# A change to a kernel

A Trainium2 kernel in Tile for eight cores. Each change is traced through the code before it is run; then its result is given, and at the end why.

## The inputs

From the reference program:

~~~python
kernel_name = 'mk_perceiver_d1_seqx_r4_73dd31'
~~~

The reference program's inputs, by name, type and shape, before any split over the cores:

~~~text
x: bfloat16 [1, 128, 512]
ctx_2048: bfloat16 [1, 12544, 512]
mask_BxS2_ff1: bfloat16 [1, 12544]
L0_xattn_Wq: bfloat16 [512, 512]
L0_xattn_bq: bfloat16 [512]
L0_xattn_Wk: bfloat16 [512, 512]
L0_xattn_bk: bfloat16 [512]
L0_xattn_Wv: bfloat16 [512, 512]
L0_xattn_bv: bfloat16 [512]
L0_xattn_Wqf: bfloat16 [64, 32]
L0_xattn_Wkf: bfloat16 [64, 32]
L0_xattn_Wo: bfloat16 [512, 512]
L0_xattn_bo: bfloat16 [512]
L0_attn_w_qkv: bfloat16 [1536, 512]
L0_attn_w_swiglu: bfloat16 [4096, 512]
L0_attn_w_out: bfloat16 [512, 2048]
L0_ffn_w_router: bfloat16 [2, 512]
L0_ffn_w_fc: bfloat16 [2, 2048, 512]
L0_ffn_w_proj: bfloat16 [2, 512, 2048]
~~~

## The kernel

This version passes the check below.

~~~python
from contextlib import ExitStack
import concourse.bass as bass
from concourse import mybir
from concourse.masks import make_identity, make_upper_triangular
AF = mybir.ActivationFunctionType
OP = mybir.AluOpType
BF = mybir.dt.bfloat16
F32 = mybir.dt.float32
GROUPS = [list(range(8))]
CORES = ("core_a", "core_b", "hbm")
NTOK = 1568
UNITS = (160, 256, 256, 256, 256, 256, 128)
REM = 32
EPS_LN = 1e-5
EPS_RMS = 1.1920929e-07
def input_shard_spec():
    return {
        "x": (None, CORES, None),
        "ctx_2048": (None, CORES, None),
        "mask_BxS2_ff1": (None, CORES),
        "L0_xattn_Wq": (CORES, None),
        "L0_xattn_bq": (CORES,),
        "L0_xattn_bv": (CORES,),
        "L0_attn_w_out": (None, CORES),
        "L0_ffn_w_fc": (None, CORES, None),
        "L0_ffn_w_proj": (None, None, CORES),
    }
def kernel(tc, ins, outs):
    nc = tc.nc
    x_in = ins["x"][0]
    ctx = ins["ctx_2048"][0]
    mask = ins["mask_BxS2_ff1"]
    with (
        tc.sbuf_pool(name="sb", bufs=1) as sb,
        tc.psum_pool(name="ps", bufs=1) as ps,
        nc.allow_non_contiguous_dma(reason="small vectors"),
        nc.allow_low_precision(reason="zeros and ones"),
        ExitStack() as stack,
    ):
        def bank(tag, shape, dt=F32):
            return ps.tile(shape, dt, tag=tag, name=tag)
        idb = sb.tile([128, 128], BF, name="idb")
        make_identity(nc, idb[:])
        rows = sb.tile([32, 128], BF, name="rows")
        nc.gpsimd.memset(rows[:], 0.0)
        def load_blocks(dst, src, engines=None):
            for i in range(4):
                eng = nc.sync if engines is None else engines[i % len(engines)]
                eng.dma_start(
                    out=dst[32 * i:32 * i + 32],
                    in_=src[:, 128 * i:128 * i + 128].rearrange("(j b) e -> b j e", b=32),
                )
        def blocks_T(dst, X):
            nc.vector.transpose(
                dst.rearrange("p c (j b) -> p j c b", b=32),
                X.rearrange("p j (a c) -> p j c a", c=4),
            )
        def col4(ap, c):
            return ap.rearrange("p (j c) -> p c j", c=4)[:, c]
        starts = [sum(UNITS[:u]) for u in range(len(UNITS))]
        xg = [sb.tile([128, n // 32, 128], BF, name=f"xg{u}") for u, n in enumerate(UNITS)]
        ct = [sb.tile([128, 4, n], BF, name=f"ct{u}") for u, n in enumerate(UNITS)]
        def load_ctx(u, engines=None):
            load_blocks(xg[u], ctx[starts[u]:starts[u] + UNITS[u]], engines)
        nfull = (NTOK - REM) // 128
        nc.scalar.dma_start(out=rows[0:4, :], in_=ins["L0_xattn_bk"][:].rearrange("(m p) -> m p", p=128))
        nc.scalar.dma_start(out=rows[5:5 + nfull, :], in_=mask[0, REM:NTOK].rearrange("(t p) -> t p", p=128))
        nc.scalar.dma_start(
            out=rows[4:5, :].rearrange("o (r a) -> o r a", r=4),
            in_=mask[0:1, 0:REM].rearrange("o (r a) -> o r a", r=1).to_broadcast([1, 4, REM]),
        )
        wk_n = sb.tile([128, 4, 512], BF, name="wk_n")
        wv_n = sb.tile([128, 4, 512], BF, name="wv_n")
        def load_nat(eng, dst, src, m0, m1):
            eng.dma_start(out=dst[:, m0:m1], in_=src[128 * m0:128 * m1].rearrange("(m p) e -> p m e", p=128))
        load_nat(nc.sync, wk_n, ins["L0_xattn_Wk"], 0, 1)
        load_nat(nc.sync, wk_n, ins["L0_xattn_Wk"], 1, 2)
        load_nat(nc.sync, wk_n, ins["L0_xattn_Wk"], 2, 4)
        load_ctx(0, (nc.scalar, nc.sync))
        load_nat(nc.sync, wv_n, ins["L0_xattn_Wv"], 0, 2)
        load_nat(nc.sync, wv_n, ins["L0_xattn_Wv"], 2, 4)
        load_ctx(1)
        wkf_n = sb.tile([64, 4, 32], BF, name="wkf_n")
        wqf_n = sb.tile([64, 2, 32], BF, name="wqf_n")
        nc.gpsimd.dma_start(out=wkf_n[:, 0], in_=ins["L0_xattn_Wkf"][:, :])
        nc.gpsimd.dma_start(out=wqf_n[:, 0], in_=ins["L0_xattn_Wqf"][:, :])
        x_own = sb.tile([16, 512], BF, name="x_own")
        nc.gpsimd.dma_start(out=x_own[:], in_=x_in[:, :])
        va = sb.tile([128, 1 + nfull, 16, 33], BF, name="va")
        nc.gpsimd.memset(va[:, 0, :, 32], 0.0)
        ones = sb.tile([128, 128], BF, name="ones")
        nc.gpsimd.memset(ones[:], 1.0 / 512.0)
        def const_col(val, name):
            t = sb.tile([128, 1], F32, name=name)
            nc.gpsimd.memset(t[:], val)
            return t
        eps_ln = const_col(EPS_LN, "eps_ln")
        eps_lr = const_col(EPS_RMS * EPS_LN, "eps_lr")
        eps_rm = const_col(EPS_RMS, "eps_rm")
        eps_y = const_col(1e-6, "eps_y")
        kvs = sb.tile([128, 8, 66], BF, name="kvs")
        nc.gpsimd.memset(kvs[:], 0.0)
        bq_c = sb.tile([64, 1], BF, name="bq_c")
        nc.gpsimd.dma_start(out=bq_c[:], in_=ins["L0_xattn_bq"][:].rearrange("(p o) -> p o", o=1))
        bv_b = sb.tile([128, 64], BF, name="bv_b")
        nc.gpsimd.dma_start(
            out=bv_b[:], in_=ins["L0_xattn_bv"][:].rearrange("(o f) -> o f", o=1).to_broadcast([128, 64])
        )
        bo_c = sb.tile([128, 4], BF, name="bo_c")
        nc.gpsimd.dma_start(out=bo_c[:], in_=ins["L0_xattn_bo"][:].rearrange("(p c) -> p c", c=4))
        rt_n = sb.tile([2, 512], BF, name="rt_n")
        nc.gpsimd.dma_start(out=rt_n[:], in_=ins["L0_ffn_w_router"][:, :])
        wq_x = sb.tile([128, 2, 128], BF, name="wq_x")
        load_ctx(2)
        load_blocks(wq_x, ins["L0_xattn_Wq"])
        load_ctx(3)
        wo_x = sb.tile([128, 16, 128], BF, name="wo_x")
        load_blocks(wo_x, ins["L0_xattn_Wo"])
        load_ctx(4)
        load_ctx(5)
        load_ctx(6)
        pid = nc.sync.partition_id()
        qkv_x = sb.tile([128, 6, 128], BF, name="qkv_x")
        for t in range(3):
            load_blocks(qkv_x[:, 2 * t:2 * t + 2], ins["L0_attn_w_qkv"][bass.ds(pid * 64 + 512 * t, 64)])
        sw_x = sb.tile([128, 16, 128], BF, name="sw_x")
        for t in range(2):
            load_blocks(sw_x[:, 8 * t:8 * t + 8], ins["L0_attn_w_swiglu"][bass.ds(pid * 256 + 2048 * t, 256)])
        wout_n = sb.tile([128, 4, 256], BF, name="wout_n")
        nc.sync.dma_start(out=wout_n[:], in_=ins["L0_attn_w_out"][:, :].rearrange("(m p) h -> p m h", p=128))
        fc_x = sb.tile([128, 16, 128], BF, name="fc_x")
        for e in range(2):
            load_blocks(fc_x[:, 8 * e:8 * e + 8], ins["L0_ffn_w_fc"][e])
        pj_n = sb.tile([128, 2, 4, 256], BF, name="pj_n")
        for e in range(2):
            nc.sync.dma_start(
                out=pj_n[:, e], in_=ins["L0_ffn_w_proj"][e].rearrange("(m p) h -> p m h", p=128)
            )
        def exchange(dst, src, **pattern):
            with tc.collective(replica_groups=GROUPS, shared_outs=[dst], sems=1) as cc:
                (recv,) = cc.sems
                inc = cc.remote_dma_broadcast_einops(dst, src, remote_sem=recv, **pattern)
                cc.wait_inc(recv, inc, acquire=[dst])
        def bc4(ap):
            return ap.rearrange("p (o t) -> p o t", o=1).to_broadcast([128, 4, 16])
        stack.enter_context(tc.manual_schedule(engines={
            mybir.EngineType.PE, mybir.EngineType.Activation, mybir.EngineType.DVE}))
        nc.scalar.preload_act_table_set("natural_log_exp_and_others")
        wkT = sb.tile([128, 4, 512], BF, name="wkT")
        wvT = sb.tile([128, 4, 512], BF, name="wvT")
        wkfT = sb.tile([128, 64], BF, name="wkfT")
        wqfT = sb.tile([64, 64], BF, name="wqfT")
        cols = sb.tile([128, 32], F32, name="cols")
        def proj_T(dst, nat, m, tag, copy):
            t = bank(tag, [128, 4, 128], BF)
            for c in range(4):
                nc.tensor.transpose(t[:, c], col4(nat[:, m], c), idb[:])
            copy(dst[:, :, 128 * m:128 * m + 128], t[:])
        proj_T(wkT, wk_n, 0, "kp0", nc.vector.tensor_copy)
        proj_T(wkT, wk_n, 1, "kp1", nc.scalar.copy)
        proj_T(wkT, wk_n, 2, "kp2", nc.vector.tensor_copy)
        proj_T(wkT, wk_n, 3, "kp3", nc.scalar.copy)
        t = bank("tp", [128, 4, 128], BF)
        nc.tensor.transpose(t[:, 2, 0:32], rows[:], idb[0:32, 0:32])
        blocks_T(ct[0], xg[0])
        nc.vector.tensor_copy(cols[:], t[:, 2, 0:32])
        nc.gpsimd.tensor_copy(va[0:REM, 0, :, 32], cols[0:REM, 4:5].to_broadcast([REM, 16]))
        for k in range(1, 1 + nfull):
            nc.gpsimd.tensor_copy(va[:, k, :, 32], cols[:, 4 + k:5 + k].to_broadcast([128, 16]))
        for m in range(3):
            nc.gpsimd.tensor_copy(wkf_n[:, 1 + m], wkf_n[:, 0])
        nc.gpsimd.tensor_copy(wqf_n[:, 1], wqf_n[:, 0])
        idf = sb.tile([128, 128], F32, name="idf")
        make_identity(nc, idf[:])
        tri = sb.tile([128, 128], BF, name="tri")
        make_upper_triangular(nc, tri[:], 1.0, True)
        kt = [sb.tile([128, 4, 256], BF, name=f"kt{s}") for s in range(2)]
        kp = [sb.tile([128, 2, 16, 64], BF, name=f"kp{s}") for s in range(2)]
        state = {"first": True}
        kv_bank = {}
        def emit_K(u, half):
            n, ktT = UNITS[u], kt[u % 2]
            p = bank("kt", [128, 2, 256])
            for mm in range(2):
                m = 2 * half + mm
                for c in range(4):
                    nc.tensor.matmul(p[:, mm, :n], wkT[:, c, 128 * m:128 * m + 128], ct[u][:, c, :n],
                                     start=(c == 0), stop=(c == 3))
            for mm in range(2):
                m = 2 * half + mm
                if u == 0:
                    nc.scalar.activation(ktT[:, m, 128:256], p[:, mm, REM:n], AF.Identity, bias=cols[:, m:m + 1])
                    nc.scalar.activation(
                        ktT[:, m, 0:128].rearrange("p (r a) -> p r a", r=4),
                        p[:, mm, 0:REM].rearrange("p (r a) -> p r a", r=1).to_broadcast([128, 4, REM]),
                        AF.Identity, bias=cols[:, m:m + 1])
                else:
                    nc.scalar.activation(ktT[:, m, :n], p[:, mm, :n], AF.Identity, bias=cols[:, m:m + 1])
        def tile_of(u, i):
            return 2 * u + i
        def emit_V(u, i):
            k = tile_of(u, i)
            p = bank("v", [128, 512])
            for c in range(4):
                if k == 0:
                    nc.tensor.matmul(p[32 * c:32 * c + 32], ct[u][:, c, 0:REM], wvT[:, c], start=True, stop=True)
                else:
                    t0 = REM + 128 * (k - 1) - starts[u]
                    nc.tensor.matmul(p[:], ct[u][:, c, t0:t0 + 128], wvT[:, c], start=(c == 0), stop=(c == 3))
            nc.vector.tensor_scalar(va[:, k, :, 0:32], p[:].rearrange("p (h d) -> p h d", d=32),
                                    cols[:, 4 + k:5 + k], None, OP.mult)
        def emit_kp(u, split):
            nt = (UNITS[u] + 127) // 128
            ktT, kpT = kt[u % 2], kp[u % 2]
            pb = [bank(f"kp{i}", [128, 2, 4, 64]) for i in range(4)]
            for t in range(nt):
                for m in range(4):
                    for i in range(4):
                        nc.tensor.matmul(pb[i][:, t, m], ktT[32 * i:32 * i + 32, m, 128 * t:128 * t + 128],
                                         wkfT[32 * i:32 * i + 32, :], start=True, stop=True)
            for i in range(4):
                o = kpT[:].rearrange("p t (m i) f -> p t m i f", i=4)[:, 0:nt, :, i]
                if split and i % 2:
                    nc.vector.tensor_scalar(o, pb[i][:, 0:nt], 0.0, None, OP.max)
                else:
                    nc.scalar.activation(o, pb[i][:, 0:nt], AF.Relu)
        def emit_kv(u):
            nt, kpT = (UNITS[u] + 127) // 128, kp[u % 2]
            for t in range(nt):
                k = tile_of(u, t)
                for h in range(16):
                    r, odd = h // 2, h % 2
                    nc.tensor.matmul(kv_bank[0][64 * odd:64 * odd + 64, r], kpT[:, t, h], va[:, k, h],
                                     start=state["first"] and r == 0, stop=u == len(UNITS) - 1,
                                     skip_group_check=True)
                state["first"] = False
        xT = sb.tile([128, 4, 16], F32, name="xT")
        xb = sb.tile([128, 4, 16], F32, name="xb")
        def norm_a(xT, name):
            x16 = sb.tile([128, 4, 16], BF, name=name + "_x16")
            nc.vector.tensor_copy(x16[:], xT)
            return x16
        def norm_b(xT, x16, name):
            st = bank("tp", [128, 16])
            for c in range(4):
                nc.tensor.matmul(st[:], ones[:], x16[:, c], start=(c == 0), stop=(c == 3))
            xc = sb.tile([128, 4, 16], F32, name=name + "_xc")
            nc.vector.tensor_tensor(xc[:], xT, bc4(st[:]), OP.subtract)
            xq = sb.tile([128, 4, 16], BF, name=name + "_xq")
            nc.scalar.activation(xq[:], xc[:], AF.Square)
            return xc, xq
        def norm_c(xc, xq, name, scale, eps, residual=None):
            vr = bank("tp", [128, 16])
            for c in range(4):
                nc.tensor.matmul(vr[:], ones[:], xq[:, c], start=(c == 0), stop=(c == 3))
            rs = sb.tile([128, 16], F32, name=name + "_rs")
            nc.scalar.activation(rs[:], vr[:], AF.Ln, scale=scale, bias=eps[:])
            nc.scalar.activation(rs[:], rs[:], AF.Exp, scale=-0.5)
            xn = sb.tile([128, 4, 16], BF, name=name + "_xn")
            nc.vector.tensor_tensor(xn[:], xc[:], bc4(rs[:]), OP.mult)
            if residual is None:
                return xn
            v2 = sb.tile([128, 16], F32, name=name + "_v2")
            nc.scalar.activation(v2[:], vr[:], AF.Ln, bias=eps_ln[:])
            nc.scalar.activation(v2[:], v2[:], AF.Exp, scale=-0.5)
            xr = sb.tile([128, 4, 16], F32, name=name + "_xr")
            nc.gpsimd.tensor_tensor(xr[:], xc[:], bc4(v2[:]), OP.mult)
            nc.gpsimd.tensor_tensor(xr[:], xr[:], residual, OP.add)
            return xn, xr
        wqT = sb.tile([128, 4, 64], BF, name="wqT")
        woT = sb.tile([128, 4, 512], BF, name="woT")
        qkvT = sb.tile([128, 4, 192], BF, name="qkvT")
        swT = sb.tile([128, 4, 512], BF, name="swT")
        fcT = sb.tile([128, 4, 512], BF, name="fcT")
        xn0a = sb.tile([128, 4, 128], BF, name="xn0a")
        bqf = sb.tile([64, 1], F32, name="bqf")
        bvf = sb.tile([128, 2, 32], F32, name="bvf")
        qT = sb.tile([64, 128], BF, name="qT")
        qpT = sb.tile([128, 128], BF, name="qpT")
        sel = sb.tile([128, 16], BF, name="sel")
        q = {}
        def task_x():
            t = bank("tp", [128, 5, 64], BF)
            for c in range(4):
                nc.tensor.transpose(t[:, c, 0:16], col4(x_own[:], c), idb[0:16, 0:16])
            nc.tensor.transpose(t[0:64, 4], wqf_n[:].rearrange("p r d -> p (r d)"), idb[0:64, 0:64])
            nc.vector.tensor_copy(xT[:], t[:, 0:4, 0:16])
            nc.vector.tensor_copy(wqfT[:], t[0:64, 4])
            nc.vector.tensor_copy(bqf[:], bq_c[:])
            nc.vector.tensor_copy(bvf[:].rearrange("p a b -> p (a b)"), bv_b[:])
            nc.vector.tensor_tensor(xb[:], xT[:], bo_c[:].rearrange("p (c o) -> p c o", o=1).to_broadcast([128, 4, 16]), OP.add)
            q["x16"] = norm_a(xT[:], "n0")
            nc.vector.tensor_reduce(sel[:], idb[:].rearrange("p (r t) -> p t r", t=16), mybir.AxisListType.X, OP.add)
        def task_n1():
            q["xc"] = norm_b(xT[:], q["x16"], "n0")
        def task_n2():
            xn0 = norm_c(*q["xc"], "n0", 1.0, eps_ln)
            exchange(xn0a[:], xn0[:], repeat="R p c t -> S p c (R t)")
        def task_q():
            pq = bank("tp", [64, 128])
            for c in range(4):
                nc.tensor.matmul(pq[:], wqT[:, c], xn0a[:, c], start=(c == 0), stop=(c == 3))
            nc.scalar.activation(qT[:], pq[:], AF.Identity, bias=bqf[:])
        def task_qf():
            pqf = bank("tp", [128, 128])
            for h in range(2):
                nc.tensor.matmul(pqf[64 * h:64 * h + 64], wqfT[32 * h:32 * h + 32], qT[32 * h:32 * h + 32], start=True, stop=True)
            nc.scalar.activation(qpT[:], pqf[:], AF.Relu)
        side = {
            1: [task_x],
            2: [task_n1, lambda: blocks_T(wqT, wq_x)],
            3: [task_n2, lambda: blocks_T(woT[:, :, 0:256], wo_x[:, 0:8])],
            4: [lambda: blocks_T(woT[:, :, 256:512], wo_x[:, 8:16]), lambda: blocks_T(qkvT, qkv_x),
                lambda: nc.gpsimd.tensor_scalar(qkvT[:, :, 0:64], qkvT[:, :, 0:64], -1.0, None, OP.mult)],
            5: [task_q, lambda: blocks_T(swT[:, :, 0:256], sw_x[:, 0:8])],
            6: [task_qf, lambda: blocks_T(swT[:, :, 256:512], sw_x[:, 8:16])],
        }
        last = len(UNITS) - 1
        for u, n in enumerate(UNITS):
            if u == 0:
                proj_T(wvT, wv_n, 0, "kv", nc.vector.tensor_copy)
                proj_T(wvT, wv_n, 1, "kp0", nc.vector.tensor_copy)
                emit_K(u, 0)
                proj_T(wvT, wv_n, 2, "kp1", nc.vector.tensor_copy)
                proj_T(wvT, wv_n, 3, "kp2", nc.vector.tensor_copy)
                t = bank("kp3", [128, 64], BF)
                nc.tensor.transpose(t[:], wkf_n[:].rearrange("p r d -> p (r d)"), idb[0:64, 0:64])
                nc.vector.tensor_copy(wkfT[:], t[:])
                kv_bank[0] = bank("kv", [128, 8, 33])
                emit_K(u, 1)
                emit_V(u, 0)
                blocks_T(ct[1], xg[1])
                emit_V(u, 1)
                emit_kp(u, False)
                continue
            emit_K(u, 0)
            emit_V(u, 0)
            if u < last:
                blocks_T(ct[u + 1], xg[u + 1])
            emit_K(u, 1)
            emit_kv(u - 1)
            emit_kp(u, u == last)
            if n == 256:
                emit_V(u, 1)
            for task in side.get(u, ()):
                task()
        emit_kv(last)
        kvp = kv_bank[0]
        nc.vector.tensor_copy(kvs[0:64, :, 0:33], kvp[0:64])
        nc.scalar.copy(kvs[64:128, :, 33:66], kvp[64:128])
        kvr = sb.tile([128, 8, 66], BF, name="kvr")
        exchange(kvr[:], kvs[:], rearrange="R p S f -> S p R f")
        woutT = sb.tile([128, 2, 512], BF, name="woutT")
        pjT = sb.tile([128, 2, 2, 512], BF, name="pjT")
        rtT = sb.tile([128, 4, 2], BF, name="rtT")
        def fill_T(dst, blk, tag, copy):
            t = bank(tag, [128, 4, 128], BF)
            for m in range(4):
                nc.tensor.transpose(t[:, m], blk(m), idb[:])
            copy(dst.rearrange("p (m o) -> p m o", m=4), t[:])
        fill_T(woutT[:, 0], lambda m: wout_n[:, m, 0:128], "kp0", lambda o, i: nc.vector.tensor_scalar(o, i, 0.5, None, OP.mult))
        fill_T(woutT[:, 1], lambda m: wout_n[:, m, 128:256], "kp1", lambda o, i: nc.scalar.mul(o, i, 0.5))
        t = bank("kp2", [128, 4, 2], BF)
        for c in range(4):
            nc.tensor.transpose(t[:, c], col4(rt_n[:], c), idb[0:2, 0:2])
        nc.vector.tensor_copy(rtT[:, :, 1:2], t[:, :, 1:2])
        nc.vector.tensor_scalar(rtT[:, :, 0:1], t[:, :, 0:1], -1.0, None, OP.mult)
        po = bank("kt", [128, 2, 33])
        for r in range(8):
            nc.tensor.matmul(po[:], qpT[:], kvr[:, r], start=(r == 0), stop=(r == 7))
        rin = sb.tile([128, 2, 1], F32, name="rin")
        o1 = sb.tile([128, 2, 32], F32, name="o1")
        o2 = sb.tile([128, 2, 32], BF, name="o2")
        nc.vector.tensor_scalar(rin[:], po[:, :, 32:33], 1e-8, None, OP.add)
        for h in range(2):
            nc.vector.scalar_tensor_tensor(o1[:, h], bvf[:, h], po[:, h, 32:33], po[:, h, 0:32], OP.mult, OP.add)
        nc.vector.reciprocal(rin[:], rin[:])
        nc.vector.tensor_tensor(o2[:], o1[:], rin[:].to_broadcast([128, 2, 32]), OP.mult)
        pt = bank("v", [64, 128], BF)
        nc.tensor.transpose(pt[:], o2[:].rearrange("p a b -> p (a b)"), idb[:])
        oT = sb.tile([64, 128], BF, name="oT")
        nc.vector.tensor_copy(oT[:], pt[:])
        oTr = sb.tile([128, 4, 16], BF, name="oTr")
        exchange(oTr[:], oT[:], rearrange="R (p c) (S t) -> S (R p) c t", sizes={"c": 4, "p": 16, "t": 16})
        for hc in range(2):
            fill_T(pjT[:, 0, hc], lambda m: pj_n[:, 0, m, 128 * hc:128 * hc + 128], f"kp{hc}",
                   nc.vector.tensor_copy if hc else nc.scalar.copy)
        blocks_T(fcT[:, :, 0:128], fc_x[:, 0:4])
        py = bank("kt", [128, 4, 16])
        for m in range(4):
            for k in range(4):
                nc.tensor.matmul(py[:, m], col4(woT[:, k], m), oTr[:, k], start=(k == 0), stop=(k == 3))
        x16 = sb.tile([128, 4, 16], BF, name="x16")
        nc.vector.tensor_tensor(x16[:], py[:], xb[:], OP.add)
        x1 = sb.tile([128, 4, 16], F32, name="x1")
        nc.vector.tensor_tensor(x1[:], py[:], xb[:], OP.add)
        xc, xq = norm_b(x1[:], x16, "n1")
        xn1, xr1 = norm_c(xc, xq, "n1", 1.0 + EPS_RMS, eps_lr, x1[:])
        xn1a = sb.tile([128, 4, 128], BF, name="xn1a")
        exchange(xn1a[:], xn1[:], repeat="R p c t -> S p c (R t)")
        for hc in range(2):
            fill_T(pjT[:, 1, hc], lambda m: pj_n[:, 1, m, 128 * hc:128 * hc + 128], f"kp{hc}",
                   nc.vector.tensor_copy if hc else nc.scalar.copy)
        pqkv = bank("v", [128, 3, 64])
        for c in range(4):
            nc.tensor.matmul(pqkv[:].rearrange("p s d -> p (s d)"), xn1a[:, c], qkvT[:, c], start=(c == 0), stop=(c == 3))
        ss = sb.tile([128, 2], F32, name="ss")
        junk = sb.tile([128, 2, 64], F32, name="junk")
        for s in range(2):
            nc.scalar.activation(junk[:, s], pqkv[:, s], AF.Square, accum_out=ss[:, s:s + 1])
        ssa = sb.tile([128, 8, 2], F32, name="ssa")
        exchange(ssa[:], ss[:], repeat="R p f -> S p R f")
        blocks_T(fcT[:, :, 128:256], fc_x[:, 4:8])
        rq = sb.tile([128, 2], F32, name="rq")
        nc.vector.tensor_reduce(rq[:], ssa[:].rearrange("p r s -> p s r"), mybir.AxisListType.X, OP.add)
        nc.scalar.activation(rq[:], rq[:], AF.Ln, scale=1.0 / 512.0, bias=eps_rm[:])
        nc.scalar.activation(rq[:], rq[:], AF.Exp, scale=-0.5)
        wb = sb.tile([128, 2, 64], BF, name="wb")
        nc.scalar.activation(wb[:, 1], pqkv[:, 1], AF.Exp, scale=rq[:, 1:2])
        nc.vector.tensor_tensor(wb[:, 0], pqkv[:, 2], wb[:, 1], OP.mult)
        eq = sb.tile([128, 64], F32, name="eq")
        nc.scalar.activation(eq[:], pqkv[:, 0], AF.Exp, scale=rq[:, 0:1])
        nc.scalar.activation(eq[:], eq[:], AF.Ln, bias=1.0)
        pc = bank("kt", [64, 2, 128])
        for s in (1, 0):
            nc.tensor.matmul(pc[:, s], wb[:, s], tri[:], start=True, stop=True)
        pe_ = bank("tp", [64, 128])
        nc.tensor.transpose(pe_[:], eq[:], idf[:])
        dn = sb.tile([64, 128], F32, name="dn")
        nc.scalar.activation(dn[:], pc[:, 1], AF.Ln, bias=eps_y[0:64])
        nc.vector.tensor_tensor(dn[:], pe_[:], dn[:], OP.add)
        nc.scalar.activation(dn[:], dn[:], AF.Exp, scale=-1.0)
        yT = sb.tile([64, 128], BF, name="yT")
        nc.vector.tensor_tensor(yT[:], pc[:, 0], dn[:], OP.mult)
        yTa = sb.tile([128, 4, 128], BF, name="yTa")
        exchange(yTa[:], yT[:], repeat="R (p c) t -> S (R p) c t", sizes={"c": 4, "p": 16})
        nc.scalar.preload_act_table(AF.Tanh)
        blocks_T(fcT[:, :, 256:384], fc_x[:, 8:12])
        pg = bank("kp0", [128, 2, 128])
        pu = bank("kp1", [128, 2, 128])
        for s, pp in ((1, pg), (0, pu)):
            for hc in range(2):
                for k in range(4):
                    nc.tensor.matmul(pp[:, hc], swT[:, k, 256 * s + 128 * hc:256 * s + 128 * hc + 128], yTa[:, k],
                                     start=(k == 0), stop=(k == 3))
        ge = sb.tile([128, 2, 128], F32, name="ge")
        nc.scalar.activation(ge[:], pg[:], AF.Tanh, scale=0.5)
        nc.scalar.preload_act_table_set("natural_log_exp_and_others")
        gs = sb.tile([128, 2, 128], F32, name="gs")
        nc.vector.scalar_tensor_tensor(gs[:], ge[:], 1.0, pg[:], OP.add, OP.mult)
        hT = sb.tile([128, 2, 128], BF, name="hT")
        nc.vector.tensor_tensor(hT[:], pu[:], gs[:], OP.mult)
        pz = bank("kp2", [128, 4, 128])
        for m in range(4):
            for hc in range(2):
                nc.tensor.matmul(pz[:, m], col4(woutT[:, hc], m), hT[:, hc], start=(hc == 0), stop=(hc == 1))
        zs = sb.tile([128, 8, 4, 16], BF, name="zs")
        zv = zs[:].rearrange("p s m t -> p m s t")
        nc.vector.tensor_copy(zv[:, 0:2], pz[:, 0:2].rearrange("p m (s t) -> p m s t", t=16))
        nc.scalar.copy(zv[:, 2:4], pz[:, 2:4].rearrange("p m (s t) -> p m s t", t=16))
        zr = sb.tile([128, 8, 64], BF, name="zr")
        exchange(zr[:], zs[:].rearrange("p s m t -> p s (m t)"), rearrange="R p S f -> S p R f")
        blocks_T(fcT[:, :, 384:512], fc_x[:, 12:16])
        pzs = bank("kt", [128, 4, 16])
        for r in range(8):
            nc.tensor.matmul(pzs[:].rearrange("p c t -> p (c t)"), idb[:], zr[:, r], start=(r == 0), stop=(r == 7))
        x26 = sb.tile([128, 4, 16], BF, name="x26")
        nc.vector.tensor_tensor(x26[:], pzs[:], xr1[:], OP.add)
        x2 = sb.tile([128, 4, 16], F32, name="x2")
        nc.vector.tensor_tensor(x2[:], pzs[:], xr1[:], OP.add)
        xc, xq = norm_b(x2[:], x26, "n2")
        xn2 = norm_c(xc, xq, "n2", 1.0, eps_ln)
        xn2a = sb.tile([128, 4, 128], BF, name="xn2a")
        exchange(xn2a[:], xn2[:], repeat="R p c t -> S p c (R t)")
        pout = bank("v", [16, 512])
        for c in range(4):
            nc.tensor.matmul(col4(pout[:], c), x2[:, c], idf[:], start=(c == 0), stop=False, skip_group_check=True)
        pf = [bank("kp0", [128, 2, 128]), bank("kp1", [128, 2, 128])]
        prt = bank("tp", [128, 1])
        aT = sb.tile([128, 2, 2, 128], BF, name="aT")
        lT = sb.tile([128, 2, 2, 128], BF, name="lT")
        lw = sb.tile([128, 2, 2, 128], BF, name="lw")
        for e in range(2):
            for hc in range(2):
                for k in range(4):
                    nc.tensor.matmul(pf[e][:, hc], fcT[:, k, 256 * e + 128 * hc:256 * e + 128 * hc + 128], xn2a[:, k],
                                     start=(k == 0), stop=(k == 3))
            if e == 0:
                for c in range(4):
                    for s in range(2):
                        nc.tensor.matmul(prt[:], xn2a[:, c], rtT[:, c, s:s + 1], start=(c + s == 0), stop=(c + s == 4))
            nc.scalar.activation(lT[:, e], pf[e][:], AF.Square)
            nc.vector.tensor_scalar(lw[:, e], pf[e][:], 0.0, 0.25, OP.is_ge, OP.max)
            nc.vector.tensor_tensor(aT[:, e], lT[:, e], lw[:, e], OP.mult)
        dl = sb.tile([128, 1], F32, name="dl")
        ad = sb.tile([128, 1], F32, name="ad")
        gt = sb.tile([128, 2], F32, name="gt")
        nc.vector.tensor_copy(dl[:], prt[:])
        nc.scalar.activation(ad[:], dl[:], AF.Abs)
        nc.scalar.activation(ad[:], ad[:], AF.Exp, scale=-1.0)
        nc.vector.tensor_scalar(ad[:], ad[:], 1.0, None, OP.add)
        nc.vector.reciprocal(ad[:], ad[:])
        nc.vector.tensor_scalar(gt[:, 0:1], dl[:], 0.0, ad[:], OP.is_le, OP.mult)
        nc.vector.tensor_scalar(gt[:, 1:2], dl[:], 0.0, ad[:], OP.is_gt, OP.mult)
        pp = [bank("kp2", [128, 512]), bank("kp3", [128, 512])]
        for e in range(2):
            for hc in range(2):
                nc.tensor.matmul(pp[e][:], aT[:, e, hc], pjT[:, e, hc], start=(hc == 0), stop=(hc == 1))
        f0 = sb.tile([128, 512], F32, name="f0")
        nc.scalar.activation(f0[:], pp[0][:], AF.Copy, scale=gt[:, 0:1])
        fs = sb.tile([128, 512], BF, name="fs")
        nc.vector.scalar_tensor_tensor(fs[:], pp[1][:], gt[:, 1:2], f0[:], OP.mult, OP.add)
        fr = sb.tile([128, 512], BF, name="fr")
        exchange(fr[:], fs[:], rearrange="R (S t) f -> S (R t) f")
        nc.tensor.matmul(pout[:], sel[:], fr[:], start=False, stop=True, skip_group_check=True)
        ob = sb.tile([16, 512], BF, name="ob")
        nc.vector.tensor_copy(ob[:, 0:256], pout[:, 0:256])
        nc.scalar.copy(ob[:, 256:512], pout[:, 256:512])
        oa = sb.tile([128, 512], BF, name="oa")
        exchange(oa[:], ob[:], repeat="R t f -> S (R t) f")
        nc.sync.dma_start(out=outs[0][0], in_=oa[:])
~~~

## The check

Each version is built for the chip and then run in the instruction-level simulator with its race detector on. The run must end, and the outputs must be finite and agree with the reference within bounds. A version can fail by a data race, a semaphore race, a deadlock, NaN or inf, wrong values, a read of memory that it has not written, or a refusal by the build. The simulator fills memory that was never written with NaN and refuses most reads of bytes that still belong to an earlier tile. Tile gives a tile its slot at its first write; tiles of one tag take their slots in the order in which the code first writes them, while other ready work may be reordered; a deadlock over slots is found when the kernel is built.

## Change 1, to the kernel above

~~~diff
--- before.py
+++ after.py
@@ -43,29 +43,29 @@
         make_identity(nc, idb[:])
         rows = sb.tile([32, 128], BF, name="rows")
         nc.gpsimd.memset(rows[:], 0.0)
-        def load_blocks(dst, src, engines=None):
+        def load_blocks(dst, src):
             for i in range(4):
-                eng = nc.sync if engines is None else engines[i % len(engines)]
-                eng.dma_start(
+                nc.sync.dma_start(
                     out=dst[32 * i:32 * i + 32],
                     in_=src[:, 128 * i:128 * i + 128].rearrange("(j b) e -> b j e", b=32),
                 )
-        def blocks_T(dst, X):
+        def blocks_T(dst, X, j0=0, j1=None):
+            j1 = X.shape[1] if j1 is None else j1
             nc.vector.transpose(
-                dst.rearrange("p c (j b) -> p j c b", b=32),
-                X.rearrange("p j (a c) -> p j c a", c=4),
+                dst.rearrange("p c (j b) -> p j c b", b=32)[:, j0:j1],
+                X.rearrange("p j (a c) -> p j c a", c=4)[:, j0:j1],
             )
         def col4(ap, c):
             return ap.rearrange("p (j c) -> p c j", c=4)[:, c]
         starts = [sum(UNITS[:u]) for u in range(len(UNITS))]
         xg = [sb.tile([128, n // 32, 128], BF, name=f"xg{u}") for u, n in enumerate(UNITS)]
         ct = [sb.tile([128, 4, n], BF, name=f"ct{u}") for u, n in enumerate(UNITS)]
-        def load_ctx(u, engines=None):
-            load_blocks(xg[u], ctx[starts[u]:starts[u] + UNITS[u]], engines)
+        def load_ctx(u):
+            load_blocks(xg[u][:], ctx[starts[u]:starts[u] + UNITS[u]])
         nfull = (NTOK - REM) // 128
-        nc.scalar.dma_start(out=rows[0:4, :], in_=ins["L0_xattn_bk"][:].rearrange("(m p) -> m p", p=128))
-        nc.scalar.dma_start(out=rows[5:5 + nfull, :], in_=mask[0, REM:NTOK].rearrange("(t p) -> t p", p=128))
-        nc.scalar.dma_start(
+        nc.gpsimd.dma_start(out=rows[0:4, :], in_=ins["L0_xattn_bk"][:].rearrange("(m p) -> m p", p=128))
+        nc.gpsimd.dma_start(out=rows[5:5 + nfull, :], in_=mask[0, REM:NTOK].rearrange("(t p) -> t p", p=128))
+        nc.gpsimd.dma_start(
             out=rows[4:5, :].rearrange("o (r a) -> o r a", r=4),
             in_=mask[0:1, 0:REM].rearrange("o (r a) -> o r a", r=1).to_broadcast([1, 4, REM]),
         )
@@ -73,10 +73,9 @@
         wv_n = sb.tile([128, 4, 512], BF, name="wv_n")
         def load_nat(eng, dst, src, m0, m1):
             eng.dma_start(out=dst[:, m0:m1], in_=src[128 * m0:128 * m1].rearrange("(m p) e -> p m e", p=128))
-        load_nat(nc.sync, wk_n, ins["L0_xattn_Wk"], 0, 1)
-        load_nat(nc.sync, wk_n, ins["L0_xattn_Wk"], 1, 2)
+        load_nat(nc.sync, wk_n, ins["L0_xattn_Wk"], 0, 2)
+        load_ctx(0)
         load_nat(nc.sync, wk_n, ins["L0_xattn_Wk"], 2, 4)
-        load_ctx(0, (nc.scalar, nc.sync))
         load_nat(nc.sync, wv_n, ins["L0_xattn_Wv"], 0, 2)
         load_nat(nc.sync, wv_n, ins["L0_xattn_Wv"], 2, 4)
         load_ctx(1)
@@ -112,25 +111,25 @@
         nc.gpsimd.dma_start(out=rt_n[:], in_=ins["L0_ffn_w_router"][:, :])
         wq_x = sb.tile([128, 2, 128], BF, name="wq_x")
         load_ctx(2)
-        load_blocks(wq_x, ins["L0_xattn_Wq"])
+        load_blocks(wq_x[:], ins["L0_xattn_Wq"])
         load_ctx(3)
         wo_x = sb.tile([128, 16, 128], BF, name="wo_x")
-        load_blocks(wo_x, ins["L0_xattn_Wo"])
+        load_blocks(wo_x[:], ins["L0_xattn_Wo"])
         load_ctx(4)
         load_ctx(5)
         load_ctx(6)
         pid = nc.sync.partition_id()
-        qkv_x = sb.tile([128, 6, 128], BF, name="qkv_x")
+        qkv_x = [sb.tile([128, 2, 128], BF, name=f"qkv_x{t}") for t in range(3)]
         for t in range(3):
-            load_blocks(qkv_x[:, 2 * t:2 * t + 2], ins["L0_attn_w_qkv"][bass.ds(pid * 64 + 512 * t, 64)])
-        sw_x = sb.tile([128, 16, 128], BF, name="sw_x")
+            load_blocks(qkv_x[t][:], ins["L0_attn_w_qkv"][bass.ds(pid * 64 + 512 * t, 64)])
+        sw_x = [sb.tile([128, 8, 128], BF, name=f"sw_x{t}") for t in range(2)]
         for t in range(2):
-            load_blocks(sw_x[:, 8 * t:8 * t + 8], ins["L0_attn_w_swiglu"][bass.ds(pid * 256 + 2048 * t, 256)])
+            load_blocks(sw_x[t][:], ins["L0_attn_w_swiglu"][bass.ds(pid * 256 + 2048 * t, 256)])
         wout_n = sb.tile([128, 4, 256], BF, name="wout_n")
         nc.sync.dma_start(out=wout_n[:], in_=ins["L0_attn_w_out"][:, :].rearrange("(m p) h -> p m h", p=128))
-        fc_x = sb.tile([128, 16, 128], BF, name="fc_x")
+        fc_x = [sb.tile([128, 8, 128], BF, name=f"fc_x{e}") for e in range(2)]
         for e in range(2):
-            load_blocks(fc_x[:, 8 * e:8 * e + 8], ins["L0_ffn_w_fc"][e])
+            load_blocks(fc_x[e][:], ins["L0_ffn_w_fc"][e])
         pj_n = sb.tile([128, 2, 4, 256], BF, name="pj_n")
         for e in range(2):
             nc.sync.dma_start(
@@ -156,13 +155,20 @@
             for c in range(4):
                 nc.tensor.transpose(t[:, c], col4(nat[:, m], c), idb[:])
             copy(dst[:, :, 128 * m:128 * m + 128], t[:])
+        zero = sb.tile([128, 512], BF, name="zero")
+        nc.vector.memset(zero[:], 0.0)
+        def warm(n, tag="v"):
+            w = bank(tag, [128, 512])
+            for _ in range(n):
+                nc.tensor.matmul(w[:], zero[:, 0:128], zero[:], start=True, stop=True)
+        warm(5)
         proj_T(wkT, wk_n, 0, "kp0", nc.vector.tensor_copy)
         proj_T(wkT, wk_n, 1, "kp1", nc.scalar.copy)
         proj_T(wkT, wk_n, 2, "kp2", nc.vector.tensor_copy)
         proj_T(wkT, wk_n, 3, "kp3", nc.scalar.copy)
         t = bank("tp", [128, 4, 128], BF)
         nc.tensor.transpose(t[:, 2, 0:32], rows[:], idb[0:32, 0:32])
-        blocks_T(ct[0], xg[0])
+        blocks_T(ct[0][:], xg[0][:])
         nc.vector.tensor_copy(cols[:], t[:, 2, 0:32])
         nc.gpsimd.tensor_copy(va[0:REM, 0, :, 32], cols[0:REM, 4:5].to_broadcast([REM, 16]))
         for k in range(1, 1 + nfull):
@@ -200,7 +206,7 @@
             return 2 * u + i
         def emit_V(u, i):
             k = tile_of(u, i)
-            p = bank("v", [128, 512])
+            p = bank("tp" if k == 1 else "v", [128, 512])
             for c in range(4):
                 if k == 0:
                     nc.tensor.matmul(p[32 * c:32 * c + 32], ct[u][:, c, 0:REM], wvT[:, c], start=True, stop=True)
@@ -308,12 +314,12 @@
             nc.scalar.activation(qpT[:], pqf[:], AF.Relu)
         side = {
             1: [task_x],
-            2: [task_n1, lambda: blocks_T(wqT, wq_x)],
-            3: [task_n2, lambda: blocks_T(woT[:, :, 0:256], wo_x[:, 0:8])],
-            4: [lambda: blocks_T(woT[:, :, 256:512], wo_x[:, 8:16]), lambda: blocks_T(qkvT, qkv_x),
+            2: [task_n1, lambda: blocks_T(wqT[:], wq_x[:])],
+            3: [task_n2, lambda: blocks_T(woT[:], wo_x[:], 0, 8)],
+            4: [lambda: blocks_T(woT[:], wo_x[:], 8, 16), lambda: [blocks_T(qkvT[:, :, 64 * t:64 * t + 64], qkv_x[t][:]) for t in range(3)],
                 lambda: nc.gpsimd.tensor_scalar(qkvT[:, :, 0:64], qkvT[:, :, 0:64], -1.0, None, OP.mult)],
-            5: [task_q, lambda: blocks_T(swT[:, :, 0:256], sw_x[:, 0:8])],
-            6: [task_qf, lambda: blocks_T(swT[:, :, 256:512], sw_x[:, 8:16])],
+            5: [task_q, lambda: blocks_T(swT[:, :, 0:256], sw_x[0][:])],
+            6: [task_qf, lambda: blocks_T(swT[:, :, 256:512], sw_x[1][:])],
         }
         last = len(UNITS) - 1
         for u, n in enumerate(UNITS):
@@ -329,14 +335,14 @@
                 kv_bank[0] = bank("kv", [128, 8, 33])
                 emit_K(u, 1)
                 emit_V(u, 0)
-                blocks_T(ct[1], xg[1])
+                blocks_T(ct[1][:], xg[1][:])
                 emit_V(u, 1)
                 emit_kp(u, False)
                 continue
             emit_K(u, 0)
             emit_V(u, 0)
             if u < last:
-                blocks_T(ct[u + 1], xg[u + 1])
+                blocks_T(ct[u + 1][:], xg[u + 1][:])
             emit_K(u, 1)
             emit_kv(u - 1)
             emit_kp(u, u == last)
@@ -385,7 +391,7 @@
         for hc in range(2):
             fill_T(pjT[:, 0, hc], lambda m: pj_n[:, 0, m, 128 * hc:128 * hc + 128], f"kp{hc}",
                    nc.vector.tensor_copy if hc else nc.scalar.copy)
-        blocks_T(fcT[:, :, 0:128], fc_x[:, 0:4])
+        blocks_T(fcT[:, :, 0:256], fc_x[0][:], 0, 4)
         py = bank("kt", [128, 4, 16])
         for m in range(4):
             for k in range(4):
@@ -410,7 +416,7 @@
             nc.scalar.activation(junk[:, s], pqkv[:, s], AF.Square, accum_out=ss[:, s:s + 1])
         ssa = sb.tile([128, 8, 2], F32, name="ssa")
         exchange(ssa[:], ss[:], repeat="R p f -> S p R f")
-        blocks_T(fcT[:, :, 128:256], fc_x[:, 4:8])
+        blocks_T(fcT[:, :, 0:256], fc_x[0][:], 4, 8)
         rq = sb.tile([128, 2], F32, name="rq")
         nc.vector.tensor_reduce(rq[:], ssa[:].rearrange("p r s -> p s r"), mybir.AxisListType.X, OP.add)
         nc.scalar.activation(rq[:], rq[:], AF.Ln, scale=1.0 / 512.0, bias=eps_rm[:])
@@ -435,7 +441,7 @@
         yTa = sb.tile([128, 4, 128], BF, name="yTa")
         exchange(yTa[:], yT[:], repeat="R (p c) t -> S (R p) c t", sizes={"c": 4, "p": 16})
         nc.scalar.preload_act_table(AF.Tanh)
-        blocks_T(fcT[:, :, 256:384], fc_x[:, 8:12])
+        blocks_T(fcT[:, :, 256:512], fc_x[1][:], 0, 4)
         pg = bank("kp0", [128, 2, 128])
         pu = bank("kp1", [128, 2, 128])
         for s, pp in ((1, pg), (0, pu)):
@@ -460,7 +466,7 @@
         nc.scalar.copy(zv[:, 2:4], pz[:, 2:4].rearrange("p m (s t) -> p m s t", t=16))
         zr = sb.tile([128, 8, 64], BF, name="zr")
         exchange(zr[:], zs[:].rearrange("p s m t -> p s (m t)"), rearrange="R p S f -> S p R f")
-        blocks_T(fcT[:, :, 384:512], fc_x[:, 12:16])
+        blocks_T(fcT[:, :, 256:512], fc_x[1][:], 4, 8)
         pzs = bank("kt", [128, 4, 16])
         for r in range(8):
             nc.tensor.matmul(pzs[:].rearrange("p c t -> p (c t)"), idb[:], zr[:, r], start=(r == 0), stop=(r == 7))
~~~

### Trace

1. The diff in order:
 - `load_blocks` loses `engines` and always issues on `nc.sync`. `blocks_T` gains `j0`, `j1`, slices both operands after the rearrange, and reads `X.shape[1]`.
 - `load_ctx` passes `xg[u][:]`. The three `rows` loads (bk, mask, mask head) move from `nc.scalar` to `nc.gpsimd`.
 - `wk_n` 0:1 and 1:2 become one DMA 0:2; `load_ctx(0)` moves before the 2:4 load.
 - `qkv_x`, `sw_x`, `fc_x` become lists of 3, 2 and 2 tiles.
 - New tile `zero` [128,512] BF, a DVE memset, and `warm(5)`, five matmuls into PSUM tag "v".
 - `emit_V` takes tag "tp" when k == 1.
 - The `side` tasks and four `fcT` transposes use the new tiles and j ranges.

2. `load_blocks`. The body is `out=dst[32 * i:32 * i + 32]`, `in_=src[:, 128 * i:128 * i + 128].rearrange("(j b) e -> b j e", b=32)`. For unit 0 the source is [160,128] → [32,5,128] and the destination `xg[0][:][0:32]` is [32,5,128]. For i=3, partitions 96:128 take columns 384:512. For fc, `ins[...][e]` gives 256 rows → j=8, matching fc_x[e] [128,8,128]. For qkv, 64 rows → j=2, matching [128,2,128]. For swiglu, 256 rows → j=8. No caller still passes `engines`: `load_ctx(0)` is called with one argument. Shapes agree.

3. `blocks_T`. Destination view "p j c b" and source view "p j c a" both have j in dim 1, with c=4 and a=32, b=32.
 - Default: ct[0] [128,4,160] → [128,5,4,32]; xg[0] → [128,5,4,32]; j 0:5 on both. `X.shape[1]` is 5, and X is now always an AP (`[:]`) or a slice of one.
 - wo: `blocks_T(woT[:], wo_x[:], 0, 8)` writes j 0..7, columns 0:256; 8..16 writes 256:512. This equals the old `woT[:, :, 0:256]`, `wo_x[:, 0:8]`.
 - fc: `fcT[:, :, 0:256]`, j 0:4 → columns 0:128, from fc_x[0] j 0:4, old fc_x j 0:4. j 4:8 → 128:256. With `fcT[:, :, 256:512]` and fc_x[1], j 0:4 → 256:384 (old fc_x j 8:12), j 4:8 → 384:512 (old 12:16). All four parts cover 0:512 before the `pf` matmuls read `fcT[:, k, ...]` for e=0,1.
 Every column is written once.

4. Does the qkv lambda bind the right `t`? `lambda: [blocks_T(qkvT[:, :, 64 * t:64 * t + 64], qkv_x[t][:]) for t in range(3)]` uses the comprehension's own t: 0, 1, 2. Destinations are 0:64, 64:128, 128:192, each j=2. The old tile held t at j 2t:2t+2, which the old transpose put at columns 64t:64t+64; identical. The Pool multiply on `qkvT[:, :, 0:64]` follows in the list and overlaps the t=0 write, a dependency Tile orders by semaphore. `pqkv` reads qkvT far later.

5. Do the list tiles share a slot? Were `qkv_x0`..`qkv_x2` to share one tag with bufs=1, the second load would wait for a transpose of the first. Each carries its own `name=f"qkv_x{t}"`, the form by which xg0..xg6 and ct0..ct6 are made; ct0 and ct1 are live together in the order written, since unit 0's V(0,1) reads ct[0] after `blocks_T(ct[1][:], ...)`. With separate loads placed before any transpose, xg0 to xg6 also have no consumer between them. Separate names therefore give separate slots, and the same holds for sw_x and fc_x.

6. Rows loads on Pool. Producer: `nc.gpsimd.memset(rows[:], 0.0)`, then DMAs to rows 0:4, 5:17 and 4:5 (nfull = 1536/128 = 12). The three are disjoint and each follows the memset through a Tile semaphore. The Trainium skill's DMA page ties transpose to HWDGE and cast to GpSimd; these are plain. No cast can be hidden either way, since the HWDGE form already ran into BF. The broadcast sits in the source, [1,4,32] with a zero step, which that page allows. The reader `nc.tensor.transpose(t[:, 2, 0:32], rows[:], ...)` waits for all three. Pool later runs `tensor_copy(va..., cols...)`, after those DMAs in program order, and nothing before them on Pool waits for PE. No cycle.

7. The merged wk load: `dst[:, 0:2]` takes source rows 0:256 as "p m e" [128,2,512]. `proj_T` m=0 and m=1 read it; m=2,3 read the 2:4 load. On sync the order is wk 0:2, ctx0, wk 2:4, wv. None of these waits for compute, so PE's later needs are met.

8. `zero` and `warm`. `nc.vector.memset(zero[:], 0.0)` writes all 512 columns before `nc.tensor.matmul(w[:], zero[:, 0:128], zero[:], start=True, stop=True)` reads. K=128, M=128, N=512; the output is 512 fp32 = 2048 B, exactly one bank. Both operands are bf16 in SBUF. Reading one tile as both operands is two reads, not a hazard. The five matmuls rewrite one region on one engine; PSUM writes land in issue order by the Trainium skill's PSUM page.
 On DVE the memset comes first in the fixed order and waits for nothing; PE's warm waits only for it.

9. Who takes tag "v" next? `emit_V(0, 0)`: `p[32 * c:32 * c + 32]`, start=True, K=128, M=32, four column tiles. `w` is read by nobody, so its release depends on PE only and PE itself comes later in order. Each start=True clears its own quadrant and overwrites, so no stale bits add. Different row tiles do not arise, since K is 128 in both. Writes of c=0..3 cover all 128 partitions before the DVE `tensor_scalar`.

10. Tag "tp" for k=1. k = 2u+i is 1 only at u=0, i=1. Sequence on "tp": the rows tile (PE transpose, DVE read `cols`), V(0,1), then task_x in u=1. DVE order: `blocks_T(ct[0])`, cols copy, wv copies, wkfT copy, V(0,0) scale, blocks_T(ct[1]), V(0,1) scale. PE's V(0,1) waits for the cols copy, which needs only the rows transpose and ct[0]'s load, both ahead of it. task_x's transposes wait for the V(0,1) scale, whose input comes from earlier PE work. No wait points forward.
 Could the [128,512] fp32 tile exceed the tag? It is 2 KiB, one bank. The tags are kp0–kp3, tp, kt, v, kv: eight banks, unchanged.
 V(0,1) reads t0 = 32 + 0 - 0, columns 32:160 of ct[0], in range. The accumulating group starts with c=0.
 After it, `norm_b` begins with start=(c == 0), so leftover bits in "tp" do not add; task_x's transposes overwrite.
 V(1,0) has k=2 and uses "v" after V(0,0)'s scale.

11. Space: only `zero`, 1024 B per partition, is new. The large tiles (xg and ct 25,088 B together, va 13,728 B, weights of 4 KiB each) sum far below 208 KiB. The removed scalar DMAs leave no hand-written waits.

12. Weighing: every transposed column keeps its old source, each new tile is filled under its own name, and the bank chains run forward. The riskiest new access is V(0,1) in "tp" between the rows transpose and task_x; `nc.vector.tensor_copy(cols[:], t[:, 2, 0:32])`, ahead of it in DVE's order, closes it. `warm` in "v" is closed by start=True in `emit_V`. The forecast is a pass.

Verdict before the run: it passes the check (chance of passing: 92 in 100).

### Result

The version passed the check.

## Why change 1 passed

A near version read memory that it had not written, or went out of bounds:

~~~text
concourse.bass_interp.WorkerFailure: Worker process crashed during simulation: 1 (exit code 1), 2 (exit code 1), 3 (exit code 1), 4 (exit code 1), 5 (exit code 1), 6 (exit code 1), 7 (exit code 1), 8 (exit code 1)
Worker 1 raised ValueError: xg0_107: access pattern [[20480, 4], [128, 160], [1, 128]] at element offset 0, with 2-byte elements, spans bytes [0, 40960) of each partition, counted from the tensor's first byte there, but the tensor's bytes there are [0, 1280). On trn2 a run past the end does not wrap into the next partition: it lands on whatever is allocated after the tensor in the same one. Keep the access inside the tensor, or allocate one tensor that covers the whole range
[cut]
~~~

From that version to this one:

~~~diff
--- before.py
+++ after.py
@@ -45,14 +45,13 @@
         nc.gpsimd.memset(rows[:], 0.0)
         def load_blocks(dst, src):
-            J = dst.shape[1]
-            nc.sync.dma_start(
-                out=dst.rearrange("(i b) j e -> i b j e", b=32),
-                in_=src.rearrange("(b j) (i e) -> i b j e", j=J, e=128),
-            )
+            for i in range(4):
+                nc.sync.dma_start(
+                    out=dst[32 * i:32 * i + 32],
+                    in_=src[:, 128 * i:128 * i + 128].rearrange("(j b) e -> b j e", b=32),
+                )
         def blocks_T(dst, X, j0=0, j1=None):
-            J = X.shape[1]
-            j1 = J if j1 is None else j1
+            j1 = X.shape[1] if j1 is None else j1
             nc.vector.transpose(
-                dst.rearrange("p c (b j) -> p j c b", j=J)[:, j0:j1],
+                dst.rearrange("p c (j b) -> p j c b", b=32)[:, j0:j1],
                 X.rearrange("p j (a c) -> p j c a", c=4)[:, j0:j1],
             )
@@ -157,4 +156,11 @@
                 nc.tensor.transpose(t[:, c], col4(nat[:, m], c), idb[:])
             copy(dst[:, :, 128 * m:128 * m + 128], t[:])
+        zero = sb.tile([128, 512], BF, name="zero")
+        nc.vector.memset(zero[:], 0.0)
+        def warm(n, tag="v"):
+            w = bank(tag, [128, 512])
+            for _ in range(n):
+                nc.tensor.matmul(w[:], zero[:, 0:128], zero[:], start=True, stop=True)
+        warm(5)
         proj_T(wkT, wk_n, 0, "kp0", nc.vector.tensor_copy)
         proj_T(wkT, wk_n, 1, "kp1", nc.scalar.copy)
@@ -201,5 +207,5 @@
         def emit_V(u, i):
             k = tile_of(u, i)
-            p = bank("v", [128, 512])
+            p = bank("tp" if k == 1 else "v", [128, 512])
             for c in range(4):
                 if k == 0:
~~~

The place that broke in the near version is the SBUF destination in `load_blocks`. The near version loaded all four blocks with one DMA, `dst.rearrange("(i b) j e -> i b j e", b=32)`, which leaves i leading and puts b, a whole-partition step, in a later dim.

For xg0 ([128, 5, 128], 640 elements a row), i steps 32 × 640 = 20480. Step b (640) folds with j (128) into one dim of 32 × 5 = 160. That is the message's `[[20480, 4], [128, 160], [1, 128]]`. Read within one partition, it spans 160 × 128 × 2 = 40960 bytes, while xg0 holds 5 × 128 × 2 = 1280 there.

The deciding rule is in the message (a run past the end does not wrap into the next partition) and in the Trainium skill's DMA page: the partition comes from dim 0 only, and later steps stay in that partition's row. That page says such a DMA builds and runs but mis-addresses.

The passing version loops `for i in range(4)` over `out=dst[32 * i:32 * i + 32]`, so dim 0 steps one partition and each run stays in its 1280 bytes. The source "(j b) e -> b j e" agrees with "p c (j b) -> p j c b" in `blocks_T`. The `warm` matmuls and the choice of "tp" in `emit_V` are absent from the near version, and the message does not concern them.

On a chip. No chip run of this version is shown, and a pass in the simulator leaves that open.

The trace in hindsight. The forecast was right. Step 2 decided it: its [32,5,128] destination keeps partitions in dim 0, though it compared shapes and did not name the rule about partition steps, and step 12 ranked the "tp" bank as riskier. One claim is false: step 10 says that the cols copy "needs only the rows transpose and ct[0]'s load", but in DVE's fixed order the memset of `zero` and the `wkT` copies for m = 0 and m = 2 also stand before it; their inputs come earlier too, so no wait points forward and the conclusion holds. Recounted: 25,088 B for xg and ct, 13,728 B for va, 1024 B for `zero`, eight PSUM tags. Step 5 inferred separate slots from the names; step 6 inferred the absence of a cast from the earlier HWDGE loads. The pass settles, in the simulator, the slots, the Pool loads, and the reuse of "v" and "tp".

To carry over. When block loads are merged or split, write out the SBUF side as [step, count] pairs and check that only dim 0 steps partitions and that the later dims stay inside the tile's bytes in one partition.
